# A change to a kernel

A Trainium2 kernel in raw Bass. Each change is traced through the code before it is run; then its result is given, and at the end why.

## The inputs

The reference program's inputs, by name, type and shape:

~~~text
x: float32 [8, 512, 256]
ctx_1024: float32 [8, 1024, 256]
L0_xattn_cos: float32 [1024, 32]
L0_xattn_sin: float32 [1024, 32]
L0_xattn_ln_lat_g: float32 [256]
L0_xattn_ln_lat_b: float32 [256]
L0_xattn_ln_ctx_g: float32 [256]
L0_xattn_ln_ctx_b: float32 [256]
L0_xattn_Wq: float32 [256, 1024]
L0_xattn_Wkv: float32 [256, 2048]
L0_xattn_Wo: float32 [1024, 256]
L0_xattn_bo: float32 [256]
L0_ffn_shared_up: float32 [1, 256, 1024]
L0_ffn_shared_down: float32 [1, 1024, 256]
L0_ffn_routed_up: float32 [8, 256, 1024]
L0_ffn_routed_down: float32 [8, 1024, 256]
L0_ffn_router_w: float32 [256, 8]
~~~

## The kernel

This version passes the check below. Parts that the changes do not touch are left out, as marked.

~~~python
from contextlib import ExitStack
from dataclasses import dataclass
import math
import concourse.bass as bass
from concourse import mybir
F32 = mybir.dt.float32
F32R = mybir.dt.float32r
I32 = mybir.dt.int32
ALU = mybir.AluOpType
ACT = mybir.ActivationFunctionType
AX = mybir.AxisListType
P = 128
# ... lines 13 to 16 left out
class Shapes:
    def __init__(self, x, ctx, cos, Wq, routed_up):
        self.B, self.N, self.D = x.shape
        self.S = ctx.shape[1]
# ... lines 21 to 30 left out
        self.BIG = (self.UNITS - 3 * self.E) // 4
        self.QUARTER = self.E - 1
        self.SMALL = (self.UNITS - 4 * self.BIG) // 2
# ... lines 34 to 39 left out
def prepare(nc, sh, es, mem, x, ctx_in, cos, sin, lat_g, lat_b, ctx_g, ctx_b, Wq, Wkv, Wo, wpack, keep):
    KD, KT, QT, PAIRS, D, N = sh.KD, sh.KT, sh.QT, sh.PAIRS, sh.D, sh.N
# ... lines 42 to 44 left out
    def sb(name, shape, at=None, dt=F32):
        if at is not None and at > free[0]:
            mem.enter_context(nc.sbuf_tensor(f"ahead_of_{name}", [P, at - free[0]], F32))
            free[0] = at
        assert at is None or at == free[0], (name, at, free[0])
        free[0] += math.prod(shape[1:])
        return mem.enter_context(nc.sbuf_tensor(name, shape, dt))
    def sem(name):
        return es.enter_context(nc.semaphore(name))
# ... lines 54 to 57 left out
    AT = dict(k_two=0, k_rope=2048, x_raw=4096, probs=7168, k_two_split=13312, o=15360, o6=18432, x_all=25088, v1=30224,
# ... lines 59 to 234 left out
    def scale_shift(act, out, src, n, k):
        return act.activation(out, src[:].rearrange("p a b -> p (a b)"), ACT.Identity, bias=gb[:, n + 1, k:k + 1],
                              scale=gb[:, n, k:k + 1])
    def scalar(act):
        for n, ap in enumerate((cos, sin)):
            act.dma_start(trig[:, n], ap.rearrange("(p t) d -> p t d", p=P)).then_inc(s_trig, 16)
        def table(n, dst):
            act.wait_ge(s_tabT, n + 1)
            for k in range(2):
                last = act.activation(dst[:, 512 * k:512 * k + 512], tp[4 + 2 * n + k][:].rearrange("p a b -> p (a b)"), ACT.Copy)
            last.then_inc(s_tab, 1)
        def wv_high(k):
            act.wait_ge(s_wvin, 16)
            act.activation(wv_part(0, k), wv_whole(k), ACT.Copy).then_inc(s_wvhi, 1)
        act.wait_ge(s_trig, 32)
        act.activation(trig4[:, 0], trig[:, 0].unsqueeze(2).broadcast_to((P, KT, 4, HD2)), ACT.Copy).then_inc(s_trig4, 1)
        for q, sign in ((0, -1.0), (1, 1.0)):
            last = act.activation(trig4[:, 1, :, q::2], trig[:, 1].unsqueeze(2).broadcast_to((P, KT, 2, HD2)), ACT.Copy, scale=sign)
        last.then_inc(s_trig4, 1)
        act.wait_ge(s_win, 32)
        for k in range(KD):
            act.activation(w_all[:, :, :, 0, k], raw[:, 0:2, :, k], ACT.Copy).then_inc(s_hi, 1)
        act.wait_ge(s_cshift, 1)
        for j in BY_ACT:
            act.activation(ctx[:, j], ctx[:, j], ACT.Identity, bias=shift[:, j:j + 1], scale=r[:, j:j + 1]).then_inc(s_cnorm, 1)
# ... lines 260 to 271 left out
    def scalar_rest(act, n, m):
        for i, (whole, high, low) in enumerate(rest_parts()):
            if n <= i < m:
                act.wait_ge(s_wrest, 32)
                act.activation(high, whole, ACT.Copy).then_inc(s_hirest, 1)
# ... lines 277 to 284 left out
def attention(nc, sh, es, mem, prep, x, ctx_in, bo, router_w, wpack, ctxT, latT, start, xn_d, xnT, xs, den_d, rden_d, keep, e_less):
    KD, KT, QT, PAIRS, D, B, N, S, HD, E = sh.KD, sh.KT, sh.QT, sh.PAIRS, sh.D, sh.B, sh.N, sh.S, sh.HD, sh.E
# ... lines 287 to 290 left out
    def sem(name):
        return es.enter_context(nc.semaphore(name))
# ... lines 293 to 297 left out
    STEPS = KT
# ... lines 299 to 318 left out
    def last(b):
        return isinstance(b, int) and b == LAST
# ... lines 321 to 324 left out
    def before(b, p, count, whole):
        if isinstance(b, int) and b >= LAST:
# ... lines 327 to 358 left out
    DW = sh.DW
# ... lines 360 to 400 left out
    sum_ps = ps("sum_ps", [P, 2, N])
# ... lines 402 to 455 left out
    def sync(sp, shared_weights, first_rows):
# ... lines 457 to 471 left out
        for i in range(2):
            sp.sem_inc(s_stage[i], 16)
        sp.sem_inc(s_dena, 16)
        sp.sem_inc(s_denc, 16)
        sp.sem_inc(s_rden, 32)
        def store_norm(to, n, normed):
            if isinstance(to, int):
# ... lines 479 to 482 left out
        def store_stage(b, kind, n, at):
# ... lines 484 to 486 left out
            elif kind == "x":
# ... lines 488 to 490 left out
            sp.wait_ge(s_lo, (LAST if isinstance(b, int) and b == B else b) * len(STAGED) + at + 1)
# ... lines 492 to 569 left out
    def gpsimd(pool):
# ... lines 571 to 592 left out
        pool.memset(v1[:, STEPS - 2:], 0.0).then_inc(s_zeroed, 1)
        pool.wait_ge(prep["lorest"], 3 * KD)
        pool.memset(probs[:, STEPS - 2 - PROBS:], 0.0).then_inc(s_zeroed, 1)
# ... lines 596 to 609 left out
        def then(b, ins):
# ... lines 611 to 613 left out
            pool.sem_inc(s_rpass, 1)
        def label_rows(b):
# ... lines 616 to 618 left out
            pool.sem_inc(s_rpass, 1)
            then(b, pool.tensor_scalar(xn_rows[:, :, D + 1], r_best[0], float(E), None, ALU.add))
        def finish_labels(b):
# ... lines 622 to 626 left out
            pool.sem_inc(s_rpass, 1)
            pool.wait_ge(s_ridx, b + 1)
            pool.sem_inc(s_rpass, 1)
# ... lines 630 to 634 left out
        def slot(b, p):
# ... lines 636 to 641 left out
            elif p < NORMS:
# ... lines 643 to 656 left out
    def tensor(pe):
        pe.sem_inc(s_pv, PROBS - 2)
        pe.sem_inc(s_phase, FIRST)
# ... lines 660 to 734 left out
        for at, (kind, i, n) in enumerate(FIRST_USES):
# ... lines 736 to 740 left out
            elif kind == "q":
# ... lines 742 to 751 left out
        pe.matmul(sum_ps[:, 1], v1[:, STEPS - 1, 0:P], v1[:, STEPS - 2:].rearrange("p t n -> p (t n)"), start=True, stop=False, skip_group_check=True)
# ... lines 753 to 757 left out
        def transpose_halves(src, k, normed, at):
            pe.wait_ge(s_normed, normed)
            pe.sem_inc(s_phase, 1)
# ... lines 761 to 786 left out
        def weigh_tile(p, j):
            for head in range(2):
                cols = P * (p % 2) + 64 * head
                last = pe.matmul(sum_ps[64 * head:64 * head + 64, p % 2], v_nat[p // 2 % 2][:, j, cols:cols + 64],
                                 probs[:, j % PROBS, head], start=j == 0, stop=j == STEPS - 1, skip_group_check=True)
            last.then_inc(s_pv, 1)
        def slot(b, p):
            G = p * STEPS
            before_p = (p - 1) % PAIRS
            def scores_of(j):
# ... lines 797 to 799 left out
                pe.wait_ge(s_exp, b * (PAIRS * STEPS) + (G + j + 1))
# ... lines 801 to 807 left out
            def rows():
                for i, (at, kind, n) in enumerate(plan(b, p)):
# ... lines 810 to 816 left out
                    elif kind == "x":
# ... lines 818 to 820 left out
            def weigh_two_of_before():
                pe.wait_ge(s_clip, b * (PAIRS * STEPS) + (G + 2))
                if p == 0:
                    pe.wait_ge(s_zeroed, 2)
                for j in (STEPS - 2, STEPS - 1):
                    weigh_tile(before_p, j)
            def weigh_two(j):
                pe.wait_ge(s_clip, b * (PAIRS * STEPS) + (G + j + 4))
# ... lines 829 to 837 left out
            def sums_of_before():
                pe.wait_ge(s_add, b * (PAIRS * STEPS) + (G + PROBS))
# ... lines 840 to 898 left out
        def last_sums():
            pe.wait_ge(s_clip, B * (PAIRS * STEPS) + 2)
            for j in (STEPS - 2, STEPS - 1):
                weigh_tile(PAIRS - 1, j)
            pe.wait_ge(s_add, B * (PAIRS * STEPS) + PROBS)
# ... lines 904 to 921 left out
    def scalar(act, split_weights):
        act.sem_inc(s_exp, 2)
        act.sem_inc(s_u, 1)
        act.sem_inc(s_dencp, 1)
        act.sem_inc(s_lgout, 1)
        def exponentiate(j):
            act.activation(probs[:, j % PROBS], scores[j % 2][:], ACT.Exp, scale=float(HD) ** -0.5).then_inc(s_exp, 1)
        def copy_k(half, src, to=kT):
            act.activation(to[:, 512 * half:512 * half + 512], proj[src][:], ACT.Copy).then_inc(s_projout, 1)
        both = proj_all[:].rearrange("p h n -> p (h n)")
        def copy_q(i, src):
            act.activation(q_split[i][:, 0], proj[src][:], ACT.Copy).then_inc(s_qhi, 1)
            act.activation(qT[:], proj[src][:], ACT.Copy).then_inc(s_projout, 1)
        def copy_queries(i):
            src = proj_all[:, :, 0:N // 2]
            act.activation(q_split[i][:, 0].rearrange("p (h n) -> p h n", h=2), src, ACT.Copy).then_inc(s_qhi, 1)
            act.activation(qT[:].rearrange("p (h n) -> p h n", h=2), src, ACT.Copy).then_inc(s_projout, 1)
        def copy_v(i, vbank, src):
            act.activation(v_nat[i][:, 2 * vbank:2 * vbank + 2].rearrange("p t n -> p (t n)"),
                           proj[src][:], ACT.Copy).then_inc(s_projout, 1)
        def copy_keys():
            act.activation(kT, both, ACT.Copy).then_inc(s_projout, 1)
        def copy_values_of(i, part):
            act.activation(v_nat[i][:, 4 * part:4 * part + 4].rearrange("p t n -> p (t n)"), both, ACT.Copy).then_inc(s_projout, 1)
        def high_k(i):
            act.activation(k_split[i][:, 0], k_rope[:], ACT.Copy).then_inc(s_khi, 1)
        prep["scalar"](act)
        for at, (kind, i, n) in enumerate(FIRST_USES):
# ... lines 950 to 955 left out
            elif kind == "q":
# ... lines 957 to 963 left out
            elif at < 4:
# ... lines 965 to 973 left out
        def to_stage(kind, n, src, at, before):
# ... lines 975 to 978 left out
            if kind == "t":
                act.activation(like(xn_T[:, n]), src, ACT.Copy)
                act.activation(like(stage[i][:, 0]), src, ACT.Copy).then_inc(s_projout, 1)
            else:
                m, k = (0, n % 2) if kind == "c" else (2, n)
                how = dict(bias=gb[:, m + 1, k:k + 1], scale=gb[:, m, k:k + 1])
                act.activation(like(whole[i]), src, ACT.Identity, **how)
                act.activation(like(stage[i][:, 0]), src, ACT.Identity, **how).then_inc(s_projout, 1)
        def normalize(dst, src, i, n):
            act.wait_ge(s_nshift, n)
            for t in range(QT):
                last = act.activation(dst[:, t], src[:, t], ACT.Identity, bias=n_shift[i][:, t:t + 1], scale=n_rstd[i][:, t:t + 1])
            last.then_inc(s_normed, 1)
        def copy_logits(to, n, src):
            act.wait_ge(s_lg, n)
            act.activation(logits[:, QT * to:QT * to + QT], src[:, 0:QT * E].rearrange("p (t e) -> p t e", e=E),
                           ACT.Copy).then_inc(s_lgout, 1)
        def copy_values(p):
            act.activation(u_sb[p % 2], sum_ps[:, p % 2], ACT.Copy).then_inc(s_u, 1)
        def slot(b, p):
            first, G = uses_before(b, p), p * STEPS
            before_p = (p - 1) % PAIRS
            def exps(*tiles):
                for t in tiles:
                    act.wait_ge(s_scores, b * (PAIRS * STEPS) + (G + t + 1))
                    act.wait_ge(s_pv, b * (PAIRS * STEPS) + (G + t + 1))
                    act.wait_ge(s_add, b * (PAIRS * STEPS) + (G + t + 1))
# ... lines 1006 to 1008 left out
            def evict(kinds, only=None):
                for i, (place, kind, n) in enumerate(plan(b, p)):
                    if kind not in kinds or only not in (None, place):
                        continue
                    act.wait_ge(s_proj, first + i + (2 if place == 1 and p in (3, 4) else 1))
# ... lines 1014 to 1016 left out
                    elif kind == "q":
                        act.wait_ge(s_qlo, b * PAIRS + (p + 2))
                        act.wait_ge(s_scores, b * (PAIRS * STEPS) + (G + STEPS))
                        copy_queries(p % 2)
                    elif kind in "cxt":
# ... lines 1022 to 1025 left out
                    else:
                        act.wait_ge(s_pv, b * (PAIRS * STEPS) + (G + PROBS))
                        copy_values_of((p // 2 + 1) % 2, p % 2)
            def high_of_next():
                act.wait_ge(s_rope, b * PAIRS + (p + 2))
                act.wait_ge(s_scores, b * (PAIRS * STEPS) + (G + 2))
# ... lines 1032 to 1037 left out
            act.wait_ge(s_pv, b * (PAIRS * STEPS) + (G + PROBS))
# ... lines 1039 to 1046 left out
            act.activation(den_sb[:], sum_ps[:, before_p % 2, 0:N // 2], ACT.Copy).then_inc(s_dencp, 1)
# ... lines 1048 to 1056 left out
            if p == 2:
                act.wait_ge(s_rps, b + 1)
                ranks, counts = (sum_ps[:, before_p % 2, QT * E * n:QT * E * (n + 1)] for n in range(2))
                act.activation(r_count[:, :, 1:], counts.rearrange("p (t e) -> p e t", e=E), ACT.Copy)
                act.activation(r_rank[:].rearrange("p t e -> p (t e)"), ranks, ACT.Copy).then_inc(s_rrank, 1)
# ... lines 1062 to 1074 left out
        def last_values():
            act.wait_ge(s_pv, B * (PAIRS * STEPS) + PROBS)
            act.wait_ge(s_o, B * PAIRS + 1)
            copy_values(PAIRS - 1)
        def last_den():
            act.wait_ge(s_den, B * PAIRS + 1)
            act.wait_ge(s_o, B * PAIRS + 2)
            act.activation(rden[:], sum_ps[:, 0], ACT.Copy).then_inc(s_last, 1)
# ... lines 1083 to 1093 left out
    def vector(v, split_weights):
        v.sem_inc(s_add, PROBS)
        v.sem_inc(s_clip, 2)
        v.sem_inc(s_o, 1)
        v.sem_inc(s_yev, 1)
# ... lines 1099 to 1204 left out
        def slot(b, p):
            n, G = b * PAIRS, p * STEPS
            def clip(j):
                v.wait_ge(s_exp, b * (PAIRS * STEPS) + (G + j + 4))
                clip_two(j)
            def next_moments():
                if p in (0, 3):
                    v.wait_ge(s_craw, 32 * b + (16 if p == 0 else 32))
                elif p == 1:
                    v.wait_ge(s_xraw, 16 * b + 16)
                elif p == 2:
# ... lines 1216 to 1219 left out
            def add_up(j):
                g = b * (PAIRS * STEPS) + (G + j + 1)
# ... lines 1222 to 1318 left out
            moments(x_out, NORMS - 1, LAST * NORMS + 2)
            norm_shift(NORMS - 1, LAST * NORMS + 2)
            add_norm(B + 1, LAST * NORMS + 2)
        def last_rows():
            for k in range(KD):
                low_stage("t", k, 2 + k, act_before(B, 0) + k + 1)
        return dict(sums=last_sums, out=last_out, rows=last_rows)
    done = dict(
        proj=(s_proj, uses_before(B, 0) + 2 + KD), out=(s_out, 16 * (B + 1)), xn=(s_xnout, 32),
        stage=[(s, 16 * (4 * LAST + 3)) for s in s_stage], klo=(s_klo, B * PAIRS), craw=(s_craw, 16 * (2 * LAST + 1)),
        xraw=(s_xraw, 16 * B), pv=(s_pv, B * PAIRS * STEPS + PROBS), scores=(s_scores, B * PAIRS * STEPS), exp=(s_exp, B * PAIRS * STEPS + 2),
        add=(s_add, B * PAIRS * STEPS + PROBS), u=(s_u, B * PAIRS + 2), last=(s_last, 1), o=(s_o, B * PAIRS + 3),
        v0=(s_pv, (B * PAIRS - 2) * STEPS + PROBS), lo=(s_lo, LAST * len(STAGED) + 4),
        lg=(s_lg, B + 1), lgout=(s_lgout, B + 2), rows_out=(s_out, 16 * B), parts=[(s, 16 * (4 * LAST + 2)) for s in s_stage],
        yev=(s_yev, y_before(B, 0) + 3), projout=(s_projout, act_before(B, 0) + KD), den=(s_den, B * PAIRS + 1))
    loads = [(s_rw, 16), (s_lat, 16 * LAST)] + [(s_ctx[i], 16 * LAST) for i in range(2)] + [(s_w[i], 16 * (3 + 4 * LAST)) for i in range(2)]
    return dict(sync=sync, gpsimd=gpsimd, tensor=tensor, scalar=scalar, vector=vector, sizes=sizes, psum=(scores, sum_ps, proj), done=done,
                loads=loads, next_rows=r_next, scattered=(s_rscat, SCATTERED * B))
@dataclass
class Tile:
    T: object
    c0: object
    u: int
    wu: int
    w: int = 512
    r: object = None
    k: object = None
    no: object = None
# ... lines 1347 to 1352 stand in the diff
    @property
    def quarter(self):
        return self.w == P
# ... lines 1356 to 1361 stand in the diff
def expert_tables(sh, sb):
    QT, NT, LISTED = sh.QT, 2 * sh.QT, sh.BIG + sh.SMALL + sh.E
    return (sb("spare", [P, QT]), sb("aside", [P, QT]), sb("chosen", [P, QT]), [sb(f"weight{i}", [P, QT]) for i in range(2)], [sb(f"dest{i}", [P, QT], I32) for i in range(2)],
            sb("e_less", [P, sh.E]), sb("meta", [P, NT, sh.DW - sh.D]), [sb(f"gate{i}", [P, NT]) for i in range(2)],
            [sb(f"idx{i}", [P, NT], I32) for i in range(2)], sb("tile_u", [P, LISTED]), sb("tile_e", [P, LISTED]),
            sb("tile_ei", [P, LISTED], I32), sb("tile_at", [P, LISTED], I32), sb("pad_at", [P, sh.E], I32))
def experts(nc, sh, es, mem, att, start, xn_d, xnT, xs, shared_up, shared_down, routed_up, routed_down, out, ident, logits, tables, keep):
    KD, QT, D, B, N, E, F = sh.KD, sh.QT, sh.D, sh.B, sh.N, sh.E, sh.F
    U, BIG, SMALL, QUARTER, DW = sh.U, sh.BIG, sh.SMALL, sh.QUARTER, sh.DW
    FT = F // P
    REG, SPARE = sh.REG, sh.SPARE
    NT = 2 * QT
    LATE = 1
    HEAD = B - LATE
    ROUTED = BIG + SMALL + QUARTER
    TAIL = BIG - QUARTER
    LISTED, SINGLES = BIG + SMALL + E, E
    LIFT = 2 * SPARE
    POOL_LOW = 2 * FT
    KU = B * N // U
    def sem(name):
        return es.enter_context(nc.semaphore(name))
    spare, aside, chosen, weight, dest, e_less, meta, gate, idx, tile_u, tile_e, tile_ei, tile_at, pad_at = tables
    tri, region, next_rows = keep["tri"][:], keep["region"][:], att["next_rows"]
    done = att["done"]
    def over(size, *shapes, dt=F32):
        tensors = [mem.enter_context(nc.sbuf_tensor(name, shape, dt)) for name, shape in shapes]
        rest = size - sum(math.prod(shape[1:]) for _, shape in shapes)
# ... lines 1390 to 1393 left out
    AT = att["sizes"]
    up, down, raw = [None, None], [None, None], [[None, None], [None, None]]
    up[0], = over(AT["wv"], ("up0", [P, 2, KD * F]), dt=F32R)
    down[0], = over(AT["ctx_all"], ("down0", [P, 2, KD * F]), dt=F32R)
# ... lines 1398 to 1407 left out
    down[1], = over(AT["o"], ("down1", [P, 2, KD * F]), dt=F32R)
# ... lines 1409 to 1411 left out
    y_sb = over(AT["stage"], ("y_sb0", [P, QT, D]), ("y_sb1", [P, QT, D]))
# ... lines 1413 to 1419 left out
    scores, sum_ps, proj = att["psum"]
# ... lines 1421 to 1433 left out
    big_no, small_no = routing([BIG, E], 1), routing([SMALL, E], 1)
# ... lines 1435 to 1439 left out
    both = routing([NT, E])
# ... lines 1441 to 1449 left out
    big_a, small_a, single_a = (routing([E], 1) for _ in range(3))
    hit, hit2 = routing([LISTED, E]), routing([LISTED, E])
    many = routing([E, KU])
    hp = [scores[i // 2][:, i % 2] for i in range(4)]
    yp = sum_ps[:].rearrange("p h (t d) -> p (h t) d", d=D)
    tp = [bank[:].rearrange("p (t c) -> p t c", c=P) for bank in proj]
    rank_ps = [bank[:, 0:NT * E] for bank in proj]
    s_cc, s_const = sem("f_cc"), sem("f_const")
    s_acc = [sem(f"f_acc{b}") for b in range(B)]
    s_r = sem("f_r")
    s_maxed, s_re = sem("f_maxed"), sem("f_re")
    s_both, s_rm = sem("f_both"), sem("f_rm")
    s_idx, s_table = sem("f_idx"), sem("f_table")
    s_stage = [sem(f"f_stage{i}") for i in range(2)]
    s_scat = [sem(f"f_scat{i}") for i in range(2)]
    s_pad = sem("f_pad")
    s_meta = sem("f_meta")
    s_scatall = sem("f_scatall")
    s_rawup, s_rawdown = [sem(f"f_rawup{i}") for i in range(2)], [sem(f"f_rawdown{i}") for i in range(2)]
    s_part = [sem(f"f_part{i}") for i in range(2)]
    s_rows = [sem(f"f_rows{i}") for i in range(2)]
    s_whi, s_wlo = sem("f_whi"), sem("f_wlo")
    s_tr = sem("f_tr")
    s_xhi, s_xlo = sem("f_xhi"), sem("f_xlo")
    s_up = sem("f_up")
    s_hhi, s_hlo = sem("f_hhi"), sem("f_hlo")
    s_dn = sem("f_dn")
    s_y = sem("f_y")
    s_addr, s_dest = sem("f_addr"), sem("f_dest")
    s_back, s_free = sem("f_back"), sem("f_free")
    s_yv = sem("f_yv")
    s_out = sem("f_out")
    def shared(b):
# ... lines 1483 to 1495 stand in the diff
                    r=k * 2 + r, k=k + r // 2, no=k * 2 + (BIG + i))
    STEPS = FT * (HEAD + TAIL) + PAIR * QUARTER + 4 * SMALL
    def late():
        return Tile(T=HEAD + ROUTED, c0=STEPS, u=0, wu=0, r=ROUTED, k=ROUTED // 2, yv=HEAD + BIG, batch=B - 1, parts=(HEAD + 1) // 2)
    def weights_of(t):
        return t.k + (1 if t.u == 0 else 0)
    def tiles(eng, body):
        first = [shared(b) for b in range(HEAD)] + [big(0), quarter(0)]
        for b in range(HEAD):
            body(*first[b:b + 3])
        with eng.Fori(0, QUARTER - 1) as k:
            body(big(k), quarter(k), big(k + 1))
            body(quarter(k), big(k + 1), quarter(k + 1))
        mid = [big(QUARTER - 1), quarter(QUARTER - 1)] + [more(j) for j in range(TAIL)] + [small(0, 0), small(0, 1)]
        for n in range(len(mid) - 2):
            body(*mid[n:n + 3])
        with eng.Fori(0, SMALL // 2 - 1) as k:
            body(small(k, 0), small(k, 1), small(k + 1, 0))
            body(small(k, 1), small(k + 1, 0), small(k + 1, 1))
        last = [small(SMALL // 2 - 1, 0), small(SMALL // 2 - 1, 1), late(), None, None]
        for n in range(3):
            body(*last[n:n + 3])
    def hidden_width(t):
        return 2 * t.w if t.half else t.w
    def own_address(t):
        return not t.half and t.batch is None and not (isinstance(t.r, int) and t.r > 2 * QUARTER)
    def own_weights(t):
        return t is not None and t.r is not None
    def both_halves_next(t):
        return isinstance(t.r, int) and t.r == 2 * QUARTER
    def not_split(t):
        return FT // 2 if own_weights(t) and t.quarter else 0
    assert TAIL % 2 == 1 and SMALL % 2 == 0 and HEAD % 2 == 1 and LATE == 1 and ACCS < B <= 2 * ACCS and N == 4 * P
    def loaders(sp):
# ... lines 1530 to 1546 left out
    def split_shared(which, eng, n):
# ... lines 1548 to 1551 left out
        whole, to = raw[0][m][:, 512 * q:512 * q + 1024], (up, down)[m][0]
        high, low = to[:, 0, 512 * q:512 * q + 1024], to[:, 1, 512 * q:512 * q + 1024]
        if which == "high":
            if c % 4 == 0:
                eng.wait_ge((s_rawup, s_rawdown)[m][0], 16)
            eng.activation(high, whole, ACT.Copy).then_inc(s_whi, 2)
# ... lines 1558 to 1560 left out
    def sync(sp, finish):
        load_up, load_down, load_part, load_acc = loaders(sp)
        def expert(t):
            return sp.value_load(tile_ei[0:1, bass.ds(t.no, 1)], min_val=0, max_val=E - 1)
        def row_of(t):
            return sp.value_load(tile_at[0:1, bass.ds(t.no, 1)], min_val=0, max_val=(SPARE if t.half else SPARE - 4) * U)
        def load_rows(at, t):
            sp.dma_start(rows[t.u][:, 0:t.q], xs[bass.ds(at, t.w)].rearrange("(p t) d -> p t d", p=P)).then_inc(s_rows[t.u], 16)
        def store(b):
            sp.wait_ge(s_y, b + 1)
            sp.wait_ge(s_yv, b + 1)
# ... lines 1572 to 1577 left out
        for b in range(HEAD - 2):
            sp.wait_ge(s_up, FT * (b + 1))
# ... lines 1580 to 1590 left out
            if b == 2:
                sp.wait_ge(s_table, 1)
                sp.wait_ge(s_wlo, FT)
                for t in (big(0), quarter(0)):
                    e = expert(t)
                    load_up(t.wu, routed_up[e])
                    load_down(t.wu, routed_down[e])
            if b > 0:
                store(b - 1)
            if b == 2:
                sp.wait_ge(s_out, 16 * (b + 0))
                for n in range(ACCS, HEAD):
                    load_acc(n)
                sp.dma_start(out_rows[B - 1], start[B - 1].rearrange("(p t) d -> p t d", p=P)).then_inc(s_out, 16)
        store(HEAD - 3)
# ... lines 1606 to 1611 left out
        for t in (big(0), quarter(0)):
            load_rows(row_of(t), t)
        for b in range(HEAD - 2, HEAD):
            store(b)
        def refill(t, to):
            if t.quarter:
                sp.wait_ge(s_wlo, t.r * FT + 2 * FT)
                e = expert(to)
                at = row_of(to)
                load_down(to.wu, routed_down[e])
                sp.wait_ge(s_up, t.c0 + t.steps)
                load_up(to.wu, routed_up[e])
            else:
                sp.wait_ge(s_wlo, t.r * FT + (FT + FT // 2))
                e = expert(to)
                at = row_of(to)
                load_up(to.wu, routed_up[e])
                sp.wait_ge(s_wlo, t.r * FT + 2 * FT)
                load_down(to.wu, routed_down[e])
            sp.wait_ge(s_tr, t.r + 1)
            sp.wait_ge(s_dest, t.r + 1)
            load_rows(at, to)
        with sp.Fori(0, QUARTER - 1) as k:
            refill(big(k), big(k + 1))
            refill(quarter(k), quarter(k + 1))
        mid = [big(QUARTER - 1), quarter(QUARTER - 1)] + [more(j) for j in range(TAIL)] + [small(0, 0), small(0, 1)]
        for n in range(len(mid) - 2):
            refill(mid[n], mid[n + 2])
        with sp.Fori(0, SMALL // 2 - 1) as k:
            for i in range(2):
                refill(small(k, i), small(k + 1, i))
        sp.wait_ge(s_wlo, FT * ROUTED - FT // 2)
        load_up(0, shared_up[0])
        sp.wait_ge(s_wlo, FT * ROUTED)
        load_down(0, shared_down[0])
        sp.wait_ge(s_up, STEPS - 4)
        load_part(B - 1, 0)
        sp.wait_ge(s_back, 64 * BIG + 32 * SMALL + 16 * QUARTER)
        sp.dma_start(acc[(B - 1) % ACCS], out_rows[B - 1]).then_inc(s_acc[B - 1], 16)
        h = QT // 2
        sp.wait_ge(s_y, HEAD + ROUTED + 1)
        sp.dma_start(out_rows[B - 1][:, 0:h], acc[(B - 1) % ACCS][:, 0:h]).then_inc(s_out, 16)
        sp.wait_ge(s_yv, HEAD + BIG + 1)
        sp.dma_start(out_rows[B - 1][:, h:], acc[(B - 1) % ACCS][:, h:]).then_inc(s_out, 16)
        sp.wait_ge(s_out, 16 * (B + 2))
        for name in ("out", "xn"):
            sp.wait_ge(*done[name])
        for s, n in done["stage"] + att["loads"]:
            sp.wait_ge(s, n)
    def gpsimd(pool, tail):
        def constants():
            pool.wait_ge(*done["pv"])
            pool.wait_ge(*done["add"])
            pool.memset(all_ones, 1.0)
            pool.memset(ones_e, 1.0)
            def number(dst, pattern, base=0, per_partition=0):
                return pool.iota(dst, pattern=pattern, base=base, channel_multiplier=per_partition, allow_small_or_imprecise_dtypes=True)
            number(meta[:, :, 0], [[N, 2], [1, QT]], base=1 + (B - 2) * N, per_partition=QT)
            number(spare[:], [[1, QT]], base=B * N + 1, per_partition=QT)
            number(unit_steps, [[0, E], [U, KU]])
            number(two_steps, [[0, E], [2 * U, KU // 2]], base=U)
            number(four_steps, [[0, E], [4 * U, KU // 4]], base=3 * U)
            number(single_no, [[1, SINGLES], [0, E]])
            number(big_no, [[1, BIG], [0, E]])
            number(u_at, [[REG, E]], base=sh.LEAD)
            number(small_no, [[1, SMALL], [0, E]]).then_inc(s_const, 1)
        for s in range(POOL_LOW):
            pool.wait_ge(s_hhi, s + 1)
            pool.tensor_tensor(hid_split[s % 4][:, 1], hid[s % 2][:], hid_split[s % 4][:, 0].bitcast(F32),
                               ALU.subtract).then_inc(s_hlo, 1)
            if s == 0:
                constants()
            if s == 3:
                tail["last_rstd"]()
        tail["zeroed"]()
        pool.wait_ge(s_idx, 1)
        for i in range(2):
            pool.wait_ge(s_stage[i], 16)
            pool.tensor_copy(stage[i][:, :, D:], meta[:, i * QT:(i + 1) * QT]).then_inc(s_meta, 1)
            pool.wait_ge(s_meta, i + 1)
            for t in range(QT):
                for n in range(2):
                    pool.indirect_dma_start(xs, bass.IndirectOffsetOnAxis(ap=idx[n][:, i * QT + t:i * QT + t + 1], axis=0),
                                            stage[i][:, t], None).then_inc(s_scat[i], 16)
                pool.wait_ge(s_scat[i], 16 * 2 * (t + 1))
        pool.wait_ge(*att["scattered"])
        pool.sem_inc(s_scatall, 1)
        pool.sem_inc(s_free, 2)
        pool.wait_ge(s_out, 16 * B)
        landed = 0
        def give_back(t, landed):
            pool.wait_ge(s_dest, t.r + 1)
            pool.wait_ge(s_y, t.T + 1)
            if not t.half:
                pool.wait_ge(s_yv, t.yv + 1)
            for q in range(t.q):
                pool.indirect_dma_start(out, bass.IndirectOffsetOnAxis(ap=dest[t.u][:, q:q + 1], axis=0),
                                        y_sb[t.u][:, q], None, compute_op=ALU.add).then_inc(s_back, 16)
            landed += 16 * t.q
            pool.wait_ge(s_back, landed)
            pool.sem_inc(s_free, 1)
            return landed
        for k in range(QUARTER):
            landed = give_back(big(k), landed)
            landed = give_back(quarter(k), landed)
        for j in range(TAIL):
            landed = give_back(more(j), landed)
        for j in range(SMALL):
            landed = give_back(small(j // 2, j % 2), landed)
    def tensor(pe, tail):
        def rank_rows():
            for name in ("projout", "yev", "lgout"):
                pe.wait_ge(*done[name])
            pe.wait_ge(s_const, 1)
            pe.wait_ge(s_both, 1)
            for bank, m in zip(rank_ps, (tri, all_ones)):
                last = pe.matmul(bank, m, both.rearrange("p t e -> p (t e)"), start=True, stop=True)
            last.then_inc(s_rm, 1)
        def up_product(t, f):
            read = t.c0 + (f - 3)
            if not isinstance(read, int) or read > 0:
                pe.wait_ge(s_hhi, read)
            for h in range(2 if t.half else 1):
                g = 2 * f + h if t.half else f
                to = hp[f % 4][:, t.w * h:t.w * h + t.w]
                if t.quarter:
                    for k in range(KD):
                        last = pe.matmul(to, raw[t.wu][0][:, k * F + g * P:k * F + (g + 1) * P], x_whole[:, k],
                                         start=k == 0, stop=k == KD - 1)
                    continue
                n = 0
                for k in range(KD):
                    for wp, xp in ((0, 0), (0, 1), (1, 0)):
                        last = pe.matmul(to, up[t.wu][:, wp, k * F + g * P:k * F + (g + 1) * P],
                                         xT[t.u][:, xp, k, 0:t.w], start=n == 0, stop=n == 3 * KD - 1)
                        n += 1
            last.then_inc(s_up, 1)
# ... lines 1749 to 1755 stand in the diff
                elif t.batch == 0:
                    pe.wait_ge(s_wlo, FT)
                    pe.wait_ge(*done["u"])
                    pe.wait_ge(*done["last"])
            hs = hid_split[f % 4]
            for h in range(2 if t.half else 1):
# ... lines 1762 to 1771 stand in the diff
            pe.wait_ge(s_rows[t.u], t.k * 16 + 16)
            if isinstance(t.r, int) and t.r == 0:
                pe.wait_ge(s_idx, 1)
            else:
                pe.wait_ge(s_xlo, t.r)
            for kd in range(KD):
                for q in range(t.q):
                    to = tp[0][:, t.q * kd + q] if t.half else tp[kd][:, q]
                    last = pe.transpose(to, rows[t.u][:, q, kd * P:(kd + 1) * P], ident[:])
            last.then_inc(s_tr, 1)
        pe.wait_ge(*done["exp"])
        pe.wait_ge(s_wlo, FT // 2)
        pe.wait_ge(s_part[0], 16)
        for f in range(2):
            up_product(shared(0), f)
        tail["sums"]()
        def body(t, n, m):
            rows_next = n is not None and n.parts is None
            if rows_next and t.half and not t.quarter:
                transpose_rows(n)
            for f in range(2, t.steps):
                up_product(t, f)
                down_product(t, f - 2)
                if t.batch == 0 and f == 3:
                    tail["out"]()
                if t.batch == 0 and f == 6:
                    tail["rows"]()
                if t.batch == 1 and f == 6:
                    rank_rows()
                if f == 3 and rows_next and not t.half:
                    transpose_rows(n)
            if rows_next and n.quarter:
                transpose_rows(m)
            if rows_next:
                if n.quarter:
                    pe.wait_ge(s_xhi, n.r + 1)
                pe.wait_ge(s_xlo, n.r + 1)
            elif n is not None:
                pe.wait_ge(s_part[n.u], 16 * n.parts + 16)
            if own_weights(n) and n.quarter:
                pe.wait_ge(s_rawup[n.u], weights_of(n) * 16 + 16)
            elif own_weights(n):
                pe.wait_ge(s_wlo, n.r * FT + (FT + FT // 2))
            for f in range(2):
                if n is not None:
                    up_product(n, f)
                down_product(t, t.steps - 2 + f)
                if t.batch == 0 and f == 0:
                    tail["route"]()
        tiles(pe, body)
    def scalar(act, tail):
        def high_weights(u, wu, c, wide, left_out=0):
            n, q = c // 4, c % 4
            act.activation((up, down)[n][wu][:, 0, 512 * q:512 * (q + wide)], raw[u][n][:, 512 * q:512 * (q + wide)],
                           ACT.Copy).then_inc(s_whi, wide + left_out)
        def hidden(s, f, wide=N):
            act.wait_ge(s_up, s + 1)
            act.activation(hid[f % 2][:, 0:wide], hp[f % 4][:, 0:wide], ACT.Gelu)
            act.activation(hid_split[f % 4][:, 0, 0:wide], hp[f % 4][:, 0:wide], ACT.Gelu).then_inc(s_hhi, 1)
        for name in ("klo", "craw", "xraw", "v0"):
            act.wait_ge(*done[name])
        for f in range(2):
            hidden(f, f)
        tail["values"]()
        tail["den"]()
        def body(t, n, m):
            wide = 2 if t.half else 1
            for f in range(2, t.steps + (2 if n is not None else 0)):
                s = t.c0 + f
                act.wait_ge(s_hlo, t.c0 + (f - 1))
                if not isinstance(s, int) or s > 3:
                    act.wait_ge(s_dn, t.c0 + (f - 3))
                hidden(s, f, hidden_width(t if f < t.steps else n))
                if t.batch == 0 and f == 5:
                    tail["norm"]()
                if t.batch == 0 and f == 6:
                    tail["rows"]()
                if t.batch == 0 and f == 8:
                    tail["logits"]()
                if t.batch == 0 and f == 9:
                    act.wait_ge(s_maxed, 1)
                    act.activation(probs, probs, ACT.Exp).then_inc(s_re, 1)
                c = (f - 2) * wide
                if both_halves_next(t) and c < FT // 2:
                    if c == 0:
                        act.wait_ge(s_up, t.c0)
                        act.wait_ge(s_rawup[n.u], weights_of(n) * 16 + 16)
                    if c == FT // 4:
                        act.wait_ge(s_dn, t.c0)
                        act.wait_ge(s_rawdown[n.u], weights_of(n) * 16 + 16)
                    high_weights(n.u, n.wu, 2 * c, 2)
                elif c < FT // 2 and own_weights(n):
                    if c == 0:
                        act.wait_ge(s_dn, t.c0)
                        if isinstance(n.r, int) and n.r == 0:
                            act.wait_ge(*done["proj"])
                        act.wait_ge(s_rawdown[n.u], weights_of(n) * 16 + 16)
                    high_weights(n.u, n.wu, c + FT // 2, wide, not_split(m) if c + wide == FT // 2 else 0)
                if c >= FT // 2 and own_weights(m) and not m.quarter and not both_halves_next(n):
                    if c == FT // 2:
                        act.wait_ge(s_up, t.c0 + t.steps)
                        act.wait_ge(s_rawup[m.u], weights_of(m) * 16 + 16)
                    high_weights(m.u, m.wu, c - FT // 2, wide)
            if t.batch is None:
                act.wait_ge(s_dn, t.c0 + t.steps)
                if t.k is not None and not t.half and not isinstance(t.r, int) and t.u == 1:
                    for s_at, n_at in done["stage"]:
                        act.wait_ge(s_at, n_at)
# ... lines 1880 to 1886 stand in the diff
        step = [0]
        def then(ins):
            step[0] += 1
            ins.then_inc(s_r, 1)
            v.wait_ge(s_r, step[0])
        def low_weights(u, wu, c, wide, at, left_out=0):
            n, q = c // 4, c % 4
            v.wait_ge(s_whi, at + (c + wide))
            dst = (up, down)[n][wu]
            v.tensor_tensor(dst[:, 1, 512 * q:512 * (q + wide)], raw[u][n][:, 512 * q:512 * (q + wide)],
                            dst[:, 0, 512 * q:512 * (q + wide)].bitcast(F32), ALU.subtract).then_inc(s_wlo, wide + left_out)
        def hidden(s, f, wide=N):
            v.wait_ge(s_hhi, s + 1)
            v.tensor_tensor(hid_split[f % 4][:, 1, 0:wide], hid[f % 2][:, 0:wide], hid_split[f % 4][:, 0, 0:wide].bitcast(F32),
                            ALU.subtract).then_inc(s_hlo, 1)
        def over_e(ap):
            return ap.unsqueeze(2).broadcast_to((P, NT, E))
        def shared_sum(t):
            v.wait_ge(s_dn, t.c0 + t.steps)
            v.wait_ge(s_acc[t.batch], 16)
            h = QT // 2
            to = acc[t.batch % ACCS]
            v.tensor_tensor(to[:, 0:h], yp[:, 0:h], to[:, 0:h], ALU.add).then_inc(s_y, 1)
            v.tensor_tensor(to[:, h:], yp[:, h:], to[:, h:], ALU.add).then_inc(s_yv, 1)
        tail["sums"]()
        tail["out"]()
        tail["rows"]()
        v.wait_ge(*done["lgout"])
# ... lines 1915 to 1962 left out
        for s in range(POOL_LOW, 2 * FT + 2):
# ... lines 1964 to 1972 left out
        def owners(lo, n, no, at, end, unit):
# ... lines 1974 to 1976 left out
            then(v.tensor_tensor(own, each(at), no, ALU.is_le))
            then(v.tensor_tensor(own2, each(end), no, ALU.is_gt))
# ... lines 1979 to 1983 left out
        def tables(part):
# ... lines 1985 to 1991 left out
            if part == 1:
                first_of(f_at, f_end, fours)
                limited(f_taken, f_at, fours, BIG)
                then(v.scalar_tensor_tensor(pairs, f_taken, -2.0, twos, ALU.mult, ALU.add))
                first_of(p_at, p_end, pairs)
                limited(p_taken, p_at, pairs, SMALL)
# ... lines 1998 to 2000 left out
            if part == 2:
# ... lines 2002 to 2007 left out
                owners(0, BIG, big_no, f_at, f_end, big_a)
            if part == 3:
                owners(BIG, SMALL, small_no, p_at, p_end, small_a)
                owners(BIG + SMALL, SINGLES, single_no, q_at, q_end, single_a)
            if part == 4:
                then(v.scalar_tensor_tensor(tile_u[:, 0:BIG], big_no[:, :, 0], 4.0, tile_u[:, 0:BIG], ALU.mult, ALU.add))
                s0, q0 = BIG, BIG + SMALL
# ... lines 2015 to 2018 left out
                then(v.tensor_scalar(tile_u[:, BIG:], tile_u[:, BIG:], float(LIFT), float(SPARE), ALU.add, ALU.min))
# ... lines 2020 to 2022 left out
                v.sem_inc(s_table, 1)
        def split_rows(n, t):
            if n.half:
                whole = [tp[0][:, 0:KD * n.q].rearrange("p (k q) c -> p k (q c)", k=KD)]
                parts = [(xT[n.u][:, 0, :, 0:n.w], xT[n.u][:, 1, :, 0:n.w])]
            else:
                whole = [bank.rearrange("p a b -> p (a b)") for bank in tp]
                parts = [(xT[n.u][:, 0, k], xT[n.u][:, 1, k]) for k in range(KD)]
            return whole, parts
        def high_rows(n, t):
            v.wait_ge(s_tr, n.r + 1)
            v.wait_ge(s_up, t.c0)
            whole, parts = split_rows(n, t)
            for src, (high, _) in zip(whole, parts):
                last = v.tensor_copy(high, src)
            last.then_inc(s_xhi, 1)
        def whole_rows(n, t):
            v.wait_ge(s_tr, n.r + 1)
            v.wait_ge(s_up, t.c0)
            for k, signal in zip(range(KD), (s_xhi, s_xlo)):
                v.tensor_copy(x_whole[:, k], tp[0][:, k]).then_inc(signal, 1)
        def low_rows(n, t, i):
            whole, parts = split_rows(n, t)
            v.wait_ge(s_xhi, n.r + 1)
            last = v.tensor_tensor(parts[i][1], whole[i], parts[i][0].bitcast(F32), ALU.subtract)
            if i == len(parts) - 1:
                last.then_inc(s_xlo, 1)
        def address(n):
            q = n.q
            v.wait_ge(s_free, n.r + 1)
            mine, first, second, more = (rows[n.u][:, 0:q, D + c] for c in range(4))
            v.scalar_tensor_tensor(aside[:, 0:q], mine, 0.0, spare[:, 0:q], ALU.is_equal, ALU.mult)
            v.scalar_tensor_tensor(chosen[:, 0:q], first, tile_e[:, bass.ds(n.no, 1)], more, ALU.is_equal, ALU.mult).then_inc(s_addr, 1)
            v.wait_ge(s_addr, n.r + 1)
            v.scalar_tensor_tensor(dest[n.u][:, 0:q], mine, -1.0, aside[:, 0:q], ALU.add, ALU.add)
            v.tensor_tensor(weight[n.u][:, 0:q], chosen[:, 0:q], second, ALU.add).then_inc(s_dest, 1)
        def weighed(t):
            h = QT // 2
            v.wait_ge(s_dn, t.c0 + t.steps)
            v.wait_ge(s_dest, t.r + 1)
            v.tensor_tensor(y_sb[t.u][:, h:], yp[:, h:], weight[t.u][:, h:].unsqueeze(2).broadcast_to((P, h, D)), ALU.mult).then_inc(s_yv, 1)
        def body(t, n, m):
            wide = 2 if t.half else 1
            if isinstance(t.T, int) and t.T in (0, 1):
                return
            for f in range(2, t.steps + (2 if n is not None else 0)):
                if t.batch is None and not t.half and f == t.steps + 1:
                    weighed(t)
                if n is not None and n.quarter and f == t.steps:
# ... lines 2072 to 2074 left out
                hidden(t.c0 + f, f, hidden_width(t if f < t.steps else n))
                if own_address(t) and f == 4:
                    address(t)
                if t.batch is not None and f == t.steps + 1:
                    shared_sum(t)
                if t.batch == 2 and f - 2 < 5:
                    tables(f - 2)
                rows_next = n is not None and n.parts is None and not t.quarter
                if rows_next and n.quarter and f == 4:
                    whole_rows(n, t)
                elif rows_next and f == (2 if t.half else 4):
# ... lines 2086 to 2091 left out
                if both_halves_next(t) and c < FT // 2:
                    low_weights(n.u, n.wu, 2 * c, 2, n.r * FT + FT)
                elif c < FT // 2 and own_weights(n):
                    low_weights(n.u, n.wu, c + FT // 2, wide, n.r * FT + FT, not_split(m) if c + wide == FT // 2 else 0)
                if c >= FT // 2 and own_weights(m) and not m.quarter and not both_halves_next(n):
                    low_weights(m.u, m.wu, c - FT // 2, wide, m.r * FT + FT)
                if n is not None and n.parts is None and not own_address(n) and f == t.steps + 1:
                    address(n)
            if n is None:
# ... lines 2101 to 2104 left out
def build(nc, x, ctx_1024, cos, sin, lat_g, lat_b, ctx_g, ctx_b, Wq, Wkv, Wo, bo,
          shared_up, shared_down, routed_up, routed_down, router_w, out):
    sh = Shapes(x, ctx_1024, cos, Wq, routed_up)
    KD, PAIRS, B, N, D = sh.KD, sh.PAIRS, sh.B, sh.N, sh.D
# ... lines 2109 to 2119 left out
    with ExitStack() as es:
# ... lines 2121 to 2127 left out
        with ExitStack() as mem:
# ... lines 2129 to 2133 left out
            with ExitStack() as first:
                prep = prepare(nc, sh, es, first, x, ctx_1024, cos, sin, lat_g, lat_b, ctx_g, ctx_b, Wq, Wkv, Wo, wpack, keep)
# ... lines 2136 to 2158 left out
def kernel(**inputs):
# ... lines 2160 to 2168 left out
    B, N, D = inputs["x"].shape
# ... lines 2170 to 2173 left out
~~~

## The check

Each version is built for the chip and then run in the instruction-level simulator with its race detector on. The run must end, and the outputs must be finite and agree with the reference within bounds. A version can fail by a data race, a semaphore race, a deadlock, NaN or inf, wrong values, a read of memory that it has not written, or a refusal by the build. The simulator fills memory that was never written with NaN and refuses most reads of bytes that still belong to an earlier tile. The race detector takes semaphore waits and drains, with what follows from them, as order. Queue order serves between TensorE's matmuls and transposes, except in the row-tile case below; on another engine it does not order a compute instruction's write after an earlier compute instruction's read, whatever the distance. It also counts as data races, when nothing orders them, two engines on one PSUM bank and 32-partition quadrant, reads included; two matmuls from different row tiles of one tiling mode into one bank and quadrant; and two Pool instructions in which different Q7 cores both read or both write the same 16 partitions, the cores being counted from each operand's start partition. A wait on an engine's compute instruction covers its earlier compute instructions. Most reads of SBUF or PSUM bytes last written under another tensor's name are refused, padding included.

## Change 1, to the kernel above

~~~diff
--- before.py
+++ after.py
@@ -1347,6 +1347,7 @@
     yv: object = None
     batch: object = None
     parts: object = None
+    after_quarter: bool = False
     @property
     def half(self):
         return self.w < 512
@@ -1356,6 +1357,9 @@
     @property
     def q(self):
         return self.w // P
+    @property
+    def first(self):
+        return 2 if self.quarter else 0
     @property
     def steps(self):
         return 4 if self.half else 8
@@ -1483,13 +1487,15 @@
         return Tile(T=b, c0=FT * b, u=b % 2, wu=0, yv=b, batch=b, parts=b // 2)
     PAIR = FT + FT // 2
     def big(k):
-        return Tile(T=k * 2 + HEAD, c0=k * PAIR + FT * HEAD, u=1, wu=1, r=k * 2, k=k, no=k, yv=k + HEAD)
+        return Tile(T=k * 2 + HEAD, c0=k * PAIR + FT * HEAD, u=1, wu=1, r=k * 2, k=k, no=k, yv=k + HEAD,
+                    after_quarter=not isinstance(k, int) or k > 0)
     def quarter(k):
-        return Tile(T=k * 2 + (HEAD + 1), c0=k * PAIR + FT * (HEAD + 1), u=0, wu=0, w=P, r=k * 2 + 1, k=k, no=k + (BIG + SMALL))
+        return Tile(T=k * 2 + (HEAD + 1), c0=k * PAIR + FT * (HEAD + 1), u=0, wu=0, w=P, r=k * 2 + 1, k=k, no=k + (BIG + SMALL),
+                    yv=k + (HEAD + 1))
     def more(j):
         r = 2 * QUARTER + j
         return Tile(T=HEAD + r, c0=FT * HEAD + PAIR * QUARTER + FT * j, u=1 - r % 2, wu=1 - r % 2, r=r, k=r // 2, no=QUARTER + j,
-                    yv=HEAD + QUARTER + j)
+                    yv=HEAD + QUARTER + j, after_quarter=j == 0)
     def small(k, i):
         r, u = 2 * QUARTER + TAIL + i, 1 - (2 * QUARTER + TAIL + i) % 2
         return Tile(T=k * 2 + (HEAD + r), c0=k * FT + (FT * (HEAD + TAIL) + PAIR * QUARTER + 4 * i), u=u, wu=u, w=N // 2,
@@ -1749,7 +1755,11 @@
         def down_product(t, f):
             pe.wait_ge(s_hlo, t.c0 + (f + 1))
             if f == 0:
-                if not isinstance(t.T, int) or t.T > 0:
+                if t.quarter:
+                    pe.wait_ge(s_yv, t.yv)
+                elif t.after_quarter:
+                    pe.wait_ge(s_y, t.T - 1)
+                elif not isinstance(t.T, int) or t.T > 0:
                     pe.wait_ge(s_y, t.T)
                 if own_weights(t):
                     pe.wait_ge(s_wlo, t.r * FT + 2 * FT)
@@ -1762,10 +1772,13 @@
                 g = 2 * f + h if t.half else f
                 for q in range(t.q):
                     if f == 0 and q == QT // 2 and (not isinstance(t.T, int) or t.T > 0):
-                        pe.wait_ge(s_yv, t.yv)
+                        if t.after_quarter:
+                            pe.wait_ge(s_y, t.T)
+                        else:
+                            pe.wait_ge(s_yv, t.yv)
                     at = t.w * h + q * P
                     for n, (hpart, wp) in enumerate(((0, 0), (1, 0), (0, 1))):
-                        last = pe.matmul(yp[:, q], hs[:, hpart, at:at + P], down[t.wu][:, wp, g * D:(g + 1) * D],
+                        last = pe.matmul(yp[:, t.first + q], hs[:, hpart, at:at + P], down[t.wu][:, wp, g * D:(g + 1) * D],
                                          start=g == 0 and n == 0 and q % 2 == 0, stop=g == FT - 1 and n == 2, skip_group_check=True)
             last.then_inc(s_dn, 1)
         def transpose_rows(t):
@@ -1880,7 +1893,7 @@
                 act.wait_ge(s_free, t.r + 1)
                 act.wait_ge(s_dest, t.r + 1)
                 for q in range(min(t.q, QT // 2)):
-                    last = act.activation(y_sb[t.u][:, q], yp[:, q], ACT.Copy, scale=weight[t.u][:, q:q + 1])
+                    last = act.activation(y_sb[t.u][:, q], yp[:, t.first + q], ACT.Copy, scale=weight[t.u][:, q:q + 1])
                 last.then_inc(s_y, 1)
         tiles(act, body)
     def vector(v, tail):
~~~

### Trace

1. The diff, hunk by hunk.
 - `Tile` gains the field `after_quarter`, default False.
 - `Tile` gains the property `first`: 2 for a quarter tile, else 0. It indexes `yp`.
 - `big(k)` gets `after_quarter=not isinstance(k, int) or k > 0`. `quarter(k)` gets `yv=k + (HEAD + 1)`. `more(j)` gets `after_quarter=j == 0`.
 - `down_product`, f == 0: a quarter waits on `s_yv` at `t.yv`, an after-quarter tile on `s_y` at `t.T - 1`, others on `s_y` at `t.T` as before.
 - `down_product`, q == 2: an after-quarter tile waits on `s_y` at `t.T`, others on `s_yv` at `t.yv`. The output becomes `yp[:, t.first + q]`.
 - ACT's evacuation reads `yp[:, t.first + q]`.

2. Geometry. `sum_ps` is `[P, 2, N]` with N == 4 * P = 512 fp32, so each half is one 2 KiB bank. `up_product` puts the 512 columns of one bank in `hp`, and `tp[kd]` holds rows per KD. `yp` is `(h t) d` with d = D. The code splits at h = QT // 2 = 2 and restarts accumulation at `q % 2 == 0`, so q 0 and 1 lie in bank 0, and q 2 and 3 in bank 1. A quarter has w = 128 and q = 1, so it moves from slot 0 (bank 0) to slot 2 (bank 1). Its loop variable q is still 0, so `start=g == 0 and n == 0 and q % 2 == 0` is true on its first matmul. By the Trainium skill's PSUM page that flag clears the written bits of the whole bank on the quadrants written, here bank 1. The bytes that ACT then reads, slot 2, are the bytes just written; index 2 of 4 is in range.

3. Does the new `yv` on a quarter disturb other users? `give_back` tests `if not t.half`, and a quarter has w < 512, so half is True. `weighed` also runs only for `not t.half`. The quarter therefore raises no `s_yv`, and the counts of big tiles stay k + HEAD + 1 after big(k).

4. The quarter's wait, middle trip, k = 1. Bank 1 was last read by DVE in `weighed(big(1))`, which takes `s_yv` to HEAD + 2. The quarter waits `s_yv >= 1 + HEAD + 1 = HEAD + 2`. That equals the release of bank 1, so PE's write, and ACT's later read after `s_dn`, follow the DVE read.

5. The tile after a quarter, k = 1. big(1) has T = HEAD + 2. The f == 0 wait is `s_y >= HEAD + 1`, which ACT reaches on finishing big(0), tile HEAD. That frees bank 0; quarter(0) no longer touches it. At q == 2 the wait is `s_y >= HEAD + 2`, reached when ACT has read quarter(0) from bank 1. DVE's `weighed(big(0))` is covered through quarter(0)'s own `s_yv` wait. This steady state holds.

6. Last quarter and `more(0)`. T = HEAD + 2 * QUARTER; T - 1 is met by big(QUARTER - 1), and T by quarter(QUARTER - 1). For `more(1)`, `s_yv >= HEAD + QUARTER + 1` is met by `weighed(more(0))`. Both are consistent.

7. First trip. Which Tile object reaches `down_product` for big tile 0? In `tiles`, `first = [shared(b) ...] + [big(0), quarter(0)]` and `body(*first[b:b + 3])` runs only for b in range(HEAD), so the integer big(0) appears only as n or m. As n it gets `up_product(n, f)`; its `down_product` is not called there. The loop `with eng.Fori(0, QUARTER - 1) as k: body(big(k), ...)` issues the down products, with k the loop value. The code itself treats that as not an int (`not isinstance(t.T, int)`).
 So on trip k = 0 the tile has `after_quarter` True, although its predecessor is shared(HEAD - 1).

8. Values on that trip: T = HEAD. At f == 0 PE waits `s_y >= HEAD - 1`. `shared_sum` raises `s_y` to b + 1, so HEAD - 1 is reached by shared(HEAD - 2). Bank 0 still holds shared(HEAD - 1), which DVE reads in `v.tensor_tensor(to[:, 0:h], yp[:, 0:h], to[:, 0:h], ALU.add).then_inc(s_y, 1)`. The former wait was `s_y >= HEAD`. At q == 2 the new wait is `s_y >= HEAD`, which covers that first add only. The second, on `yp[:, h:]`, signals `s_yv`, and the former `s_yv >= HEAD` wait is gone for this tile. A wait covers earlier instructions of DVE, not this later one.

9. Does another PE wait cover the two adds? The candidates:
 - `pe.wait_ge(s_hlo, t.c0 + (f + 1))` asks for c0 + 1. DVE's body for shared(HEAD - 1) does `hidden(t.c0 + f, ...)` for f = 8 and 9, the next tile's first two, and calls `shared_sum` only after f == t.steps + 1 = 9's hidden. So c0 + 1, even c0 + 2, precedes the adds.
 - `pe.wait_ge(s_wlo, t.r * FT + 2 * FT)` is 16 for r = 0. DVE raises it through `low_weights` at c < FT // 2, f = 2 to 5, before the adds.
 - `up_product(big, 2)` waits `s_hhi >= c0 - 1`, an ACT count from before the adds; ACT's hidden calls shown wait on `s_hlo` and `s_dn`, not on `s_y`.
 - `s_xlo` for r = 0 is raised from rows work around f == 4; some of those DVE lines are left out, but the count needed must land before PE issues the up products of big(0), whose results DVE's f = 8 hidden consumes before `shared_sum`.
 None follows the adds.

10. Can the loop itself order them? PE, ACT and DVE each run `tiles(eng, body)` with their own `eng.Fori`; no cross-engine wait is printed there. DVE's adds wait on `s_dn` from PE's last shared down product, plus `s_acc`; PE then goes on to big(0)'s product 2 and to slots 0 and 1 of down product 0 with no wait on the adds, and to slots 2 and 3 with a wait on the first add only. Bank 0 is written by PE while DVE may read it, and bank 1 likewise.

11. Other hazards. Waiting for smaller or already produced counts adds no cycle: the quarter's `s_yv` release comes from `weighed(big(k))`, which DVE runs after big(k)'s `s_dn`, all issued earlier on PE. Each `s_y` value is still raised once by a known tile. Operands remain fp32 PSUM reads by ACT, which is legal.

12. Weighing. Steady trips and the exit from the loop are ordered. The first trip is not: the runtime k makes `after_quarter` true after a shared tile, and PE's matmuls into both banks of `yp` lose their order after DVE's reads of shared(HEAD - 1). The detector counts missing order, and the PSUM page also forbids PE and DVE meeting in one bank and quadrant. A data race on `sum_ps` is forecast, ahead of any wrong sum in the last shared batch that might follow from it.

Verdict before the run: it fails with a data race (chance of passing: 4 in 100).

### Result

The version failed with a data race.

~~~text
PsumBankConflict: PSUM bank conflict (core 0): DVE READ(sum_ps) and the earlier PE WRITE(sum_ps) both use PSUM bank 4, partitions 0-31, and nothing orders them: the earlier instruction is PE instruction #12645 and engine DVE is only synchronized with PE instructions through #12633.
Prior Instruction I-6678 :  PE Matmult out=[dt.float32@sum_ps_set+256:[[1024, 128], [1, 256]]] in=[dt.float32r@down1_set+2048:[[4096, 128], [1, 256]], dt.float32r@hid_split0_set+128:[[1024, 128], [1, 128]]] start_tensor_calc=False stop_tensor_calc=False tile_size=(128, 128) tile_position=(0, 0) 
Current Instruction I-12350 : DVE TensorTensor wait:S[f_acc6]>=16 out=[dt.float32@acc0_set:[[1024, 128], [1, 512]]] in=[dt.float32@sum_ps_set:[[1024, 128], [1, 512]], dt.float32@acc0_set:[[1024, 128], [1, 512]]] op=AluOpType.add  update:S[f_y]++1
~~~

## Trying a fix

Steps 7 and 8 found it. DVE's `f_acc6` add is the first add of shared(HEAD - 1); PE's write from `down1_set` to `sum_ps_set+256` is big tile 0, slot 1. Waiting on `s_yv` at `t.yv` covers both adds, and later trips' quarters already waited for that count.

~~~diff
--- before.py
+++ after.py
@@ -1759,4 +1759,5 @@
                     pe.wait_ge(s_yv, t.yv)
                 elif t.after_quarter:
+                    pe.wait_ge(s_yv, t.yv)
                     pe.wait_ge(s_y, t.T - 1)
                 elif not isinstance(t.T, int) or t.T > 0:
~~~

On trip 0 `s_yv >= HEAD` follows DVE's second add and so its first, before any write to either bank. For k > 0, and for `more(0)`, the preceding quarter already waited for the same count. The needed `s_dn` increments are issued earlier, so no cycle arises. All `s_yv` increments come from DVE. The remaining risk is another order that the quarter's dropped `s_y` wait once supplied. Chance of passing: 88 in 100.

The patched version passed the check.

The run confirms that the added `s_yv` wait orders both adds of shared(HEAD - 1) before PE's writes; the patched version was not run on a chip. It cures the fault and keeps the whole change. It gives up one overlap: on trip 0 the writes to slots 0 and 1 also wait for the `yp[:, h:]` add, needed only from q == 2. On later trips and for `more(0)` the preceding quarter has already waited for this count.

## Why change 1 failed

A wait chosen for the tile after a quarter must still cover the last reader of the bank when the predecessor is a shared tile. The check requires order between two engines on one PSUM bank and quadrant. Before the change, `pe.wait_ge(s_y, t.T)` at f == 0 required the first add, and `pe.wait_ge(s_yv, t.yv)` at q == 2 required the second.

On a chip. A chip could be harmed (not run). The PSUM page says colliding accesses raise an error and spoil data, and here the shared sum can be overwritten before it is read.

The trace in hindsight. Steps 7 to 9 hold and decided it: the loop value of k makes `after_quarter` true at k = 0, and no other PE wait follows the adds. Step 9's remark on `s_xlo` touched left-out lines but rested on a printed order. The second hazard of step 8, the bank 1 write against the `yp[:, h:]` add, was not shown by a run of its own; in the patched version the same `s_yv` wait at f == 0 orders it.

To carry over. When a wait is chosen by a tile's predecessor and the tile is built with a loop value, test trip 0 inside the `Fori`: a Python `isinstance` test cannot tell it from later trips, so its wait must still cover the tile that came before the loop.
